# A change to a kernel

A Trainium2 kernel in raw Bass. Each change is traced through the code before it is run; then its result is given, and at the end why.

## The inputs

From the reference program:

~~~python
kernel_name = 'mk_decoder_preln_d1_seqx_r4_5d173c'
~~~

The reference program's inputs, by name, type and shape:

~~~text
x: float32 [8, 512, 256]
ctx_1024: float32 [8, 64, 256]
L0_attn_Wqa: float32 [256, 64]
L0_attn_Wqb: float32 [64, 256]
L0_attn_Wkva: float32 [256, 32]
L0_attn_Wkvb: float32 [32, 128]
L0_attn_Wout: float32 [256, 256]
L0_attn_bout: float32 [256]
L0_xattn_wq: float32 [256, 1024]
L0_xattn_wk: float32 [256, 1024]
L0_xattn_wv: float32 [256, 1024]
L0_xattn_wo: float32 [1024, 256]
L0_xattn_bo: float32 [256]
L0_xattn_w1: float32 [256, 1024]
L0_xattn_b1: float32 [1024]
L0_xattn_w2: float32 [1024, 256]
L0_xattn_b2: float32 [256]
L0_xattn_ln1_g: float32 [256]
L0_xattn_ln1_b: float32 [256]
L0_xattn_ln2_g: float32 [256]
L0_xattn_ln2_b: float32 [256]
L0_ffn_W1: float32 [1024, 256]
L0_ffn_b1: float32 [1024]
L0_ffn_W2: float32 [256, 1024]
L0_ffn_b2: float32 [256]
~~~

## The kernel

This version passes the check below. Parts that the changes do not touch are left out, as marked.

~~~python
from collections import namedtuple
from contextlib import ExitStack
import numpy as np
import concourse.bass as bass
from concourse import mybir
F32 = mybir.dt.float32
F32R = mybir.dt.float32r
BF16 = mybir.dt.bfloat16
ALU = mybir.AluOpType
ACT = mybir.ActivationFunctionType
AX_X = mybir.AxisListType.X
P = 128
B = 8
S = 512
# ... lines 15 to 23 left out
R = QL + KVL
# ... lines 25 to 27 left out
XT = XI // P
# ... lines 29 to 37 left out
MROWS = 3
# ... lines 39 to 64 left out
def project_phase(nc, a, scr):
    with ExitStack() as ctx:
# ... lines 67 to 70 left out
        def sem(name):
            return ctx.enter_context(nc.semaphore("p1_" + name))
# ... lines 73 to 96 left out
        low = sb("low", [R, 2, S], F32)
# ... lines 98 to 193 left out
        def _(dve):
# ... lines 195 to 216 left out
            for src, n in ((wq, E), (wq_swap, E), (wk, KW), (wk_swap, KW)):
# ... lines 218 to 220 left out
                last = nc.vector.tensor_tensor(wl[:, at:at + n], src[:, :], wh[:, at:at + n].bitcast(F32), ALU.subtract)
# ... lines 222 to 234 left out
            def normalise(k):
                dve.wait_ge(rstd_ready, 1)
                dve.sem_inc(rstd_ready, -1)
                for t in range(TT):
                    last = nc.vector.tensor_scalar(xn[:, k, t, :], x[:, k, t, :], mv[:, k, t, 0:1],
                                                   rstd[:, k, t:t + 1], ALU.subtract, ALU.mult)
                last.then_inc(xn_ready, 1)
                nc.vector.engine_nop().then_inc(x_free, 1)
            def low_part(k):
                dve.wait_ge(low_ready, 1)
                dve.sem_inc(low_ready, -1)
                nc.vector.tensor_tensor(lowl[:, k, :], low[:, k, :], lowh[:, k, :].bitcast(F32), ALU.subtract).then_inc(low_parts, 1)
            def pair(ahead):
                for step in range(RING + 3):
# ... lines 249 to 256 left out
                    if 2 <= step < RING + 2:
# ... lines 258 to 261 left out
                        nc.vector.tensor_tensor(rem[0:rows, n], rot[0:rows, n], part[0][0:rows, n],
                                                ALU.subtract).then_inc(rem_ready, 1)
                    if step >= 3:
# ... lines 265 to 268 left out
                        nc.vector.tensor_tensor(part[2][0:rows, n], rem[0:rows, n], part[1][0:rows, n],
                                                ALU.subtract).then_inc(parts_ready, 1)
# ... lines 271 to 309 left out
        def _(act):
# ... lines 311 to 314 left out
            def transposed(k):
                act.wait_ge(T_ready, 1)
                act.sem_inc(T_ready, -1)
                nc.scalar.activation(xnT[:, k, 0, :], psT[0][:, :], ACT.Copy)
                nc.scalar.activation(xnT[:, k, 1, :], psT[1][:, :], ACT.Copy).then_inc(xnT_ready, 1)
            def low_rank(k):
                act.wait_ge(L_ready, 1)
                act.sem_inc(L_ready, -1)
                nc.scalar.activation(low[:, k, :], low_bank[k][0:R, :], ACT.Copy)
                nc.scalar.activation(lowh[:, k, :], low_bank[k][0:R, :], ACT.Copy).then_inc(low_ready, 1)
            def pair(ahead):
                for step in range(RING + 2):
                    if step < RING:
                        k, u = divmod(step, UNITS)
                        rows = P if u < 2 else KW
                        if u == 0:
# ... lines 331 to 334 left out
                            nc.scalar.activation(v[:, k, :, :, 0:D].rearrange("p g t d -> p t g d"), psV[:, :, :, :],
                                                 ACT.Copy).then_inc(V_free, 1)
# ... lines 337 to 343 left out
                        nc.scalar.activation(part[0][0:rows, step], rot[0:rows, step], ACT.Copy).then_inc(hi_ready, 1)
                    if step == RING and ahead:
                        transposed(1)
                    if step >= 2:
# ... lines 348 to 351 left out
                        nc.scalar.activation(part[1][0:rows, n], rem[0:rows, n], ACT.Copy).then_inc(mid_ready, 1)
# ... lines 353 to 363 left out
        def _(pe):
# ... lines 365 to 379 left out
            def values(k):
                pe.wait_ge(V_free, 1)
                pe.sem_inc(V_free, -1)
                for t in range(TT):
                    last = nc.tensor.matmul(psV[:, t, :, :].rearrange("p g d -> p (g d)"), low[:, k, t * P:(t + 1) * P],
# ... lines 385 to 437 left out
def attend_phase(nc, a, scr, splits, split_sems):
    with ExitStack() as ctx:
# ... lines 440 to 443 left out
        def sem(name):
            return ctx.enter_context(nc.semaphore("p2_" + name))
# ... lines 446 to 463 left out
        stage = [sb(f"stage{i}", [P, SPLIT], F32) for i in range(2)]
# ... lines 465 to 500 left out
        def place(s, turn=True):
            return s + 1 if turn and s >= TURN else s
# ... lines 503 to 599 left out
        def _(pool):
# ... lines 601 to 606 left out
            def split(g):
                rows = mx[:, g * G:(g + 1) * G, :].rearrange("p h t -> p (h t)")
                hi, mid, low = (msplit[:, g, i, :] for i in range(MROWS))
# ... lines 610 to 614 left out
                nc.gpsimd.tensor_tensor(mrem[:, :], rows, hi, ALU.subtract).then_inc(pool_step, 1)
# ... lines 616 to 620 left out
                nc.gpsimd.tensor_tensor(low, mrem[:, :], mid, ALU.subtract).then_inc(split_ready, 1)
# ... lines 622 to 646 left out
        def _(act):
# ... lines 648 to 652 left out
            def out(g):
# ... lines 654 to 657 left out
                nc.scalar.activation(o[:, g % 2, :], psO[:, :], ACT.Copy).then_inc(o_ready, 1)
            def maxima(bank, g):
                act.wait_ge(S_ready, 1)
                act.sem_inc(S_ready, -1)
                nc.scalar.activation(mrows[:, g, :], bank[0:MROWS * NG, 0:P], ACT.Copy).then_inc(exp_done, 1)
                act.drain().then_inc(m_ready, 1)
            def batch(first, has_next):
                for g in range(KVH):
                    turn = g + 1 < KVH or has_next
                    for s, (j, r0, n) in enumerate(SUNITS):
# ... lines 668 to 673 left out
                        nc.scalar.activation(probs[:, g % 2, at:at + n * w], psS[place(s, turn) % SB][:, 0:n * w], ACT.Exp,
# ... lines 675 to 686 left out
        def _(pe):
# ... lines 688 to 732 left out
            WAITED = (KVH - 1) * RING + place(LAST[1]) + 1
            def batch(k, first, has_next):
# ... lines 735 to 744 left out
                for g in range(KVH):
# ... lines 746 to 751 left out
                    for s in range(len(SUNITS)):
                        if turn and s == TURN:
                            maxima(ring(TURN, start), (g + 1) % KVH)
                        score_cols(ring(place(s, turn), start), k, g, s)
                        if rows and s in ROWS_AT:
                            score_rows(*ahead, ROWS_AT.index(s))
                        if s == PV2_AT and (g >= 1 or not first):
                            for j in (2, 3):
                                exps(start - RING + place(LAST[j]) + 1)
                                values(k if g >= 1 else 1 - k, (g - 1) % KVH, j)
                        if s == PV0_AT:
                            exps(start + place(OUT_AT + 1, turn) + 1)
                            values(k, g, 0)
                        if s == PV1_AT:
                            exps(start + place(LAST[1], turn) + 1)
# ... lines 767 to 790 left out
def prepare_phase(nc, a, scr, w, cw):
    with ExitStack() as ctx:
# ... lines 793 to 796 left out
        def sem(name):
            return ctx.enter_context(nc.semaphore("p3_" + name))
# ... lines 799 to 847 left out
        stage = [nh[:, i].bitcast(F32).rearrange("p t n -> p (t n)") for i in range(2)]
# ... lines 849 to 942 left out
        def _(act):
# ... lines 944 to 953 left out
            nc.scalar.activation(w["all_columns"][:, :], psMN[MN_BANKS - 1][:, 0:w["ncols"]], ACT.Copy).then_inc(cols_done, 1)
            act.wait_ge(cols_done, 1)
            act.sem_inc(cols_done, -1)
            for u in units:
# ... lines 958 to 966 left out
                elif u[0] == K_:
# ... lines 968 to 974 left out
                    nc.scalar.activation(k[:, t % 2, cols], tile[:, :], ACT.Copy)
# ... lines 976 to 978 left out
                elif u[0] == V_:
# ... lines 980 to 982 left out
                    nc.scalar.activation(v[:, t % 2, i * S:(i + 1) * S], tile[:, :], ACT.Copy).then_inc(KV_free, 1)
                    if i == 1:
                        act.drain().then_inc(v_ready, 1)
                    if t == 0 and i == 1:
                        act.wait_ge(wo_in, 16)
                        act.sem_inc(wo_in, -16)
                        nc.scalar.activation(woh[:, :, :], wo[:, :, :], ACT.Copy).then_inc(woh_ready, 1)
# ... lines 990 to 992 left out
                elif u[0] == M_:
# ... lines 994 to 997 left out
                    for side in range(2):
                        r = slice(side * XD, (side + 1) * XD)
                        last = nc.scalar.activation(bdh[r, 4 * i:4 * i + 4, r], m[r, :, r], ACT.Copy)
                    last.then_inc(bdh_ready, 1)
                elif u[0] == N_:
# ... lines 1003 to 1011 left out
                    nc.scalar.activation(nh[:, z, 2 * i:2 * i + 2, :].rearrange("p t n -> p (t n)"), tile[:, :],
                                         ACT.Copy).then_inc(nh_ready, 1)
        @block.vector
        def _(dve):
# ... lines 1016 to 1033 left out
            def ternary(tile, i, cc, nn):
# ... lines 1035 to 1041 left out
                nc.vector.scalar_tensor_tensor(out=tern, in0=stage[i], scalar=half[:, 0:1], in1=tern,
                                               op0=ALU.is_gt, op1=ALU.subtract).then_inc(tern_ready, 1)
# ... lines 1044 to 1059 left out
            for t in range(NTILE):
                last = nc.vector.tensor_scalar(cx[:, t, :], cx[:, t, :], mv[:, t, 0:1], rstd[:, t:t + 1], ALU.subtract, ALU.mult)
            last.then_inc(cn_ready, 1)
            for u in units:
                tile = bank[u][0]
                if u[0] == C_:
# ... lines 1066 to 1068 left out
                    nc.vector.tensor_tensor(cnl[:, c, :], cnT[:, c, :], cnh[:, c, :].bitcast(F32), ALU.subtract
# ... lines 1070 to 1074 left out
                elif u[0] == T_:
                    _, i, q = u
                    if i == 0 and q == 0:
# ... lines 1078 to 1080 left out
                        nc.vector.tensor_tensor(wol[:, :, :], wo[:, :, :], woh[:, :, :].bitcast(F32), ALU.subtract).then_inc(wo_parts, 1)
# ... lines 1082 to 1088 left out
                elif u[0] == M_:
# ... lines 1090 to 1093 left out
                    for side in range(2):
                        r = slice(side * XD, (side + 1) * XD)
                        last = nc.vector.tensor_tensor(bdl[r, 4 * i:4 * i + 4, r], m[r, :, r],
                                                       bdh[r, 4 * i:4 * i + 4, r].bitcast(F32), ALU.subtract)
                    last.then_inc(bd_ready, 1)
                    nc.vector.engine_nop().then_inc(MN_free, 1)
                elif u[0] == N_:
# ... lines 1101 to 1104 left out
                    nc.vector.tensor_tensor(nl[:, z, cols, :].rearrange("p t n -> p (t n)"), tile[:, :],
                                            nh[:, z, cols, :].rearrange("p t n -> p (t n)").bitcast(F32), ALU.subtract
# ... lines 1107 to 1170 left out
                                dst, src = tile[:, (y * 2 + c) * P:(y * 2 + c + 1) * P], raw[:, c, (2 * q + y) * P:(2 * q + y + 1) * P]
                            last = nc.tensor.transpose(dst, src, ident[:, :])
                    last.then_inc(ternT_ready, 1)
                elif u[0] == M_:
                    _, t, z, i = u
                    if (z, i) == (0, 0):
                        pe.wait_ge(kn_ready, 1)
                        pe.sem_inc(kn_ready, -1)
                        pe.wait_ge(v_ready, 1)
                        pe.sem_inc(v_ready, -1)
                    rows = slice(z * CTX, (z + 1) * CTX)
                    for y in range(4):
                        cols = slice((4 * i + y) * P, (4 * i + y + 1) * P)
                        last = nc.tensor.matmul(tile[:, y * P:(y + 1) * P], v[rows, t % 2, cols], k[rows, t % 2, cols],
                                                start=True, stop=True)
                    last.then_inc(M_ready, 1)
                elif u[0] == N_:
                    _, t, z, i = u
                    if (t, z, i) == (0, 0, 0):
                        pe.wait_ge(wo_parts, 1)
                        pe.sem_inc(wo_parts, -1)
                    if i % 2 == 0:
                        pe.wait_ge(bd_ready, 1)
                        pe.sem_inc(bd_ready, -1)
                    for y in range(2):
                        x = 2 * i + y
                        dst = tile[:, y * E:(y + 1) * E]
                        nc.tensor.matmul(dst, bdh[:, x, :], woh[:, x, :], start=True, stop=False)
                        nc.tensor.matmul(dst, bdh[:, x, :], wol[:, x, :], start=False, stop=False)
                        last = nc.tensor.matmul(dst, bdl[:, x, :], woh[:, x, :], start=False, stop=True)
                    last.then_inc(N_ready, 1)
            pe.wait_ge(KV_free, KV_BANKS)
            pe.sem_inc(KV_free, -KV_BANKS)
            pe.wait_ge(MN_free, MN_BANKS)
            pe.sem_inc(MN_free, -MN_BANKS)
def mix_phase(nc, a, scr, w, out):
    with ExitStack() as ctx:
        def sb(name, shape, dt):
            return ctx.enter_context(nc.sbuf_tensor("p4_" + name, shape, dt))
        def ps(name, shape):
            return ctx.enter_context(nc.psum_tensor("p4_" + name, shape, F32))
        def sem(name):
            return ctx.enter_context(nc.semaphore("p4_" + name))
        LAG = 3
        SQ = 4
        Q, M, X, T = "query", "mlp", "cross", "ternary"
        Stage = namedtuple("Stage", "name kind first pair")
        QUERY, TERNARY = Stage("query", Q, 0, 0), Stage("ternary", T, 0, 1)
        MLP, CROSS = Stage("mlp", M, 2, 0), Stage("cross", X, 1, 1)
        LAST_CROSS = Stage("last cross", X, 2, 0)
        MLP_6, MLP_7 = Stage("mlp 6", M, 1, 1), Stage("mlp 7", M, 0, 0)
        TERNARY_6, TERNARY_7 = Stage("ternary 6", T, 2, 1), Stage("ternary 7", T, 1, 0)
        ROUND_0, ROUND_1, ROUND = (QUERY, CROSS), (QUERY, MLP, CROSS), (QUERY, TERNARY, MLP, CROSS)
# ... lines 1224 to 1230 stand in the diff
        eps = sb("eps", [P, TT], F32)
        mhalf = sb("mhalf", [P, TT], F32)
        biases = sb("biases", [P, 4, E], F32)
        select = sb("select", [P, XT, 32], F32)
        signs = sb("signs", [P, 4], F32)
        minus = signs[:, 0:1]
        o = sb("o", [P, C, S], F32)
        oh, ol = sb("oh", [P, C, S], F32R), sb("ol", [P, C, S], F32R)
        xin = sb("xin", [P, TT, E], F32)
        x1 = sb("x1", [P, TT, E], F32)
        q0 = sb("q0", [P, TT, E], F32)
        z = sb("z", [P, TT, E], F32)
        base = sb("base", [P, TT, E], F32)
        x1b = sb("x1b", [P, TT, E], F32)
        x2 = sb("x2", [P, TT, E], F32)
        stats = sb("stats", [P, TT, 6], F32)
        mv1, mv2, mv3 = (sb(f"mv{i}", [P, TT, 2], F32) for i in (1, 2, 3))
        var1, var2, var3 = (sb(f"var{i}", [P, TT], F32) for i in (1, 2, 3))
        rstd1, rstd2, rstd3 = (sb(f"rstd{i}", [P, TT], F32) for i in (1, 2, 3))
        both1 = sb("both1", [P, TT], F32)
        feat = sb("feat", [P, C, S], F32)
        fh, fl = sb("fh", [P, C, S], F32R), sb("fl", [P, C, S], F32R)
        bh, bl = sb("bh", [P, C, S], F32R), sb("bl", [P, C, S], F32R)
        th, tl = sb("th", [P, C, S], F32R), sb("tl", [P, C, S], F32R)
        q = sb("q", [P, XT, S], F32)
        sq = sb("sq", [P, SQ, S], F32)
        h = sb("h", [P, LAG, S], F32)
        hh, hl = sb("hh", [P, LAG, S], F32R), sb("hl", [P, LAG, S], F32R)
        nw = [sb(f"n{i}", [P, XT, E], F32R) for i in range(2)]
        n2 = sb("n2", [P, P], F32)
        rh, rs = sb("rh", [P, P], F32R), sb("rs", [P, S], F32R)
        psG = [ps(f"psG{i}", [P, S]) for i in range(LAG)]
        psY = [ps(f"psY{i}", [P, S]) for i in range(4)]
        psT = ps("psT", [P, S])
        sums = psY[2 * S_PAIR]
        const_in = sem("const_in")
        bias_in = sem("bias_in")
        consts = sem("consts")
        xb_ready = sem("xb_ready")
        x2_go = sem("x2_go")
        x2b_ready = sem("x2b_ready")
        act_go = sem("act_go")
        pool_go = sem("pool_go")
        o_in = sem("o_in")
        x_in = sem("x_in")
        ox_free = sem("ox_free")
        n_in = sem("n_in")
        n_free = sem("n_free")
        out_ready = sem("out_ready")
        out_done = sem("out_done")
        step = sem("step")
        pool_step = sem("pool_step")
        o_parts = sem("o_parts")
        var1_ready, var2_ready, var3_ready = (sem(f"var{i}_ready") for i in (1, 2, 3))
        rs1_ready, rs2_ready, rs3_ready = (sem(f"rs{i}_ready") for i in (1, 2, 3))
        q0_ready = sem("q0_ready")
        T_free = sem("T_free")
        x1b_ready = sem("x1b_ready")
        q0b_ready = sem("q0b_ready")
        cross_added = sem("cross_added")
        base_ready = sem("base_ready")
        z_ready = sem("z_ready")
        T_ready = sem("T_ready")
        z_done = sem("z_done")
        z_parts = sem("z_parts")
        q_ready = sem("q_ready")
        sq_ready = sem("sq_ready")
        sq_free = sem("sq_free")
        n2_ready = sem("n2_ready")
        norm_ready = sem("norm_ready")
        rn_ready = sem("rn_ready")
        s_ready = sem("s_ready")
        qn_ready = sem("qn_ready")
        qh_dve, qh_pool = sem("qh_dve"), sem("qh_pool")
        qn_dve, qn_pool = sem("qn_dve"), sem("qn_pool")
        g_ready = sem("g_ready")
        h_ready = sem("h_ready")
        h_parts = sem("h_parts")
        attn_ready = sem("attn_ready")
        mlp_ready = sem("mlp_ready")
        cross_ready = sem("cross_ready")
        ffn_ready = sem("ffn_ready")
        pair_free = [sem(f"pair_free{i}") for i in range(2)]
        bias_rows = ("L0_attn_bout", "L0_xattn_bo", "L0_xattn_b2", "L0_ffn_b2")
        BOUT, BO, B2, FB2 = range(4)
        block = ctx.enter_context(nc.Block())
        @block.sync
        def _(sp):
            def load_o(b):
                for c in range(C):
                    heads = slice(c * H // C, (c + 1) * H // C)
                    sp.dma_start(o[:, c, :], scr["o"][b].rearrange("g (r x) t -> (g r) x t", r=G)[heads, 0:D, :]).then_inc(o_in, 16)
                    sp.dma_start(ol[:, c, :].bitcast(F32), scr["rden"][b, heads, :].unsqueeze(1).broadcast_to([H // C, D, S])
                                 ).then_inc(o_in, 16)
            def load_x(b):
                sp.dma_start(xin[:, :, :], a["x"][b].rearrange("(t p) f -> p t f", p=P)).then_inc(x_in, 16)
            def load_n(b):
                for i in range(2):
                    sp.dma_start(nw[i][:, :, :].rearrange("p t n -> p (t n)").bitcast(F32), scr["n"][b, i]).then_inc(n_in, 16)
            def store(b, rows):
                sp.wait_ge(out_ready, 1)
                sp.sem_inc(out_ready, -1)
                sp.dma_start(out[b].rearrange("(t p) f -> p t f", p=P), rows[:, :, :]).then_inc(out_done, 16)
            def next_n(b):
                sp.wait_ge(n_free, 1)
                sp.sem_inc(n_free, -1)
                load_n(b)
            def next_o(b):
                sp.wait_ge(ox_free, 1)
                sp.sem_inc(ox_free, -1)
                load_o(b)
                load_x(b)
            load_o(0)
            load_x(0)
            sp.dma_start(ident[:, :], a["ident"]).then_inc(const_in, 16)
            for i, name in enumerate(bias_rows):
                sp.dma_start(biases[:, i, :], a[name].unsqueeze(0).broadcast_to([P, E])).then_inc(bias_in, 16)
            sp.dma_start(select[:, :, :].rearrange("p (i t) n -> p i (t n)", i=2), a["selectors"][XT:XT + 2].rearrange("i p m -> p i m")
                         ).then_inc(const_in, 16)
            sp.dma_start(signs[:, :], a["selectors"][XT + 2, :, 0:4]).then_inc(const_in, 16)
            load_n(0)
            next_o(1)
            next_o(2)
            next_n(1)
            next_o(3)
            with sp.Fori(2, B - 2) as b:
                next_n(b)
                store(b - 2, x2)
                next_o(b + 2)
            next_n(B - 2)
            store(B - 4, x2)
            next_n(B - 1)
            store(B - 3, x2)
            store(B - 2, x2)
            store(B - 1, xin)
            sp.wait_ge(out_done, 2 * 16)
        @block.gpsimd
        def _(pool):
            def then(*args):
                nc.gpsimd.tensor_tensor(*args).then_inc(pool_step, 1)
                pool.wait_ge(pool_step, 1)
                pool.sem_inc(pool_step, -1)
            def rsqrt(mv, var, rstd, var_ready, rs_ready):
                pool.wait_ge(var_ready, 1)
                pool.sem_inc(var_ready, -1)
                then(var[:, :], mv[:, :, 1], eps[:, :], ALU.add)
                nc.gpsimd.tensor_tensor(rstd[:, :], var[:, :], mhalf[:, :], ALU.pow).then_inc(rs_ready, 1)
            def rsqrt_twice():
                pool.wait_ge(var1_ready, 1)
                pool.sem_inc(var1_ready, -1)
                then(var1[:, :], mv1[:, :, 1], eps[:, :], ALU.add)
                then(rstd1[:, :], var1[:, :], mhalf[:, :], ALU.pow)
                then(var1[:, :], rstd1[:, :], rstd1[:, :], ALU.mult)
                then(var1[:, :], var1[:, :], mv1[:, :, 1], ALU.mult)
                then(var1[:, :], var1[:, :], eps[:, :], ALU.add)
                then(var1[:, :], var1[:, :], mhalf[:, :], ALU.pow)
                nc.gpsimd.tensor_tensor(both1[:, :], var1[:, :], rstd1[:, :], ALU.mult).then_inc(rs1_ready, 1)
            def biased(dst, src, bias):
                return nc.gpsimd.tensor_tensor(dst[:, :, :], src[:, :, :], biases[:, bias, :].unsqueeze(1).broadcast_to([P, TT, E]), ALU.add)
            def rows_in():
                pool.wait_ge(x_in, 16)
                pool.sem_inc(x_in, -16)
                biased(xin, xin, BOUT).then_inc(xb_ready, 1)
            def low(s):
                pool.wait_ge(qh_pool, 1)
                pool.sem_inc(qh_pool, -1)
                nc.gpsimd.tensor_tensor(hl[:, s, :], h[:, s, :], hh[:, s, :].bitcast(F32), ALU.subtract).then_inc(qn_pool, 1)
            def x2_rows(rows):
                rsqrt(mv3, var3, rstd3, var3_ready, rs3_ready)
                pool.wait_ge(x2_go, 1)
                pool.sem_inc(x2_go, -1)
                biased(rows, rows, FB2).then_inc(x2b_ready, 1)
            def cross_rows(dst):
                pool.wait_ge(cross_added, 1)
                pool.sem_inc(cross_added, -1)
                nc.gpsimd.tensor_tensor(dst[:, :, :], q0[:, :, :], x1b[:, :, :], ALU.add).then_inc(base_ready, 1)
                rsqrt(mv2, var2, rstd2, var2_ready, rs2_ready)
            def q0_rows():
                pool.wait_ge(q0_ready, 1)
                pool.sem_inc(q0_ready, -1)
                biased(q0, q0, BO).then_inc(q0b_ready, 1)
                biased(x1b, x1, B2).then_inc(x1b_ready, 1)
            def lows(stage):
                for m in range(POOL_FROM, XT):
                    low(place(stage, m))
            def round_0():
                rows_in()
                q0_rows()
                rsqrt_twice()
                lows(CROSS)
            def round_1():
                rows_in()
                cross_rows(base)
                q0_rows()
                rsqrt_twice()
                lows(CROSS)
            def round_():
                x2_rows(x2)
                cross_rows(base)
                rows_in()
                q0_rows()
                rsqrt_twice()
                lows(CROSS)
            def last_round():
                x2_rows(x2)
                cross_rows(base)
                q0_rows()
                lows(LAST_CROSS)
                cross_rows(xin)
                x2_rows(x2)
                x2_rows(xin)
            pool.wait_ge(bias_in, 16 * 4)
            pool.sem_inc(bias_in, -(16 * 4))
            rows_in()
            pool.wait_ge(pool_go, 1)
            pool.sem_inc(pool_go, -1)
            rsqrt_twice()
            round_0()
            round_1()
            with pool.Fori(2, B - 1):
                round_()
            last_round()
        @block.scalar
        def _(act):
            def gelu(bias, s, m):
                act.wait_ge(g_ready, 1)
                act.sem_inc(g_ready, -1)
                nc.scalar.activation(h[:, s, :], psG[s][:, :], ACT.Gelu, bias=bias[:, m:m + 1])
                nc.scalar.activation(hh[:, s, :], psG[s][:, :], ACT.Gelu, bias=bias[:, m:m + 1]).then_inc(h_ready, 1)
            def norms():
                act.wait_ge(n2_ready, 1)
                act.sem_inc(n2_ready, -1)
                nc.scalar.activation(n2[:, :], sums[:, 0:P], ACT.Sqrt).then_inc(norm_ready, 1)
            def affine(hi, g, b, c):
                act.wait_ge(T_ready, 1)
                act.sem_inc(T_ready, -1)
                nc.scalar.activation(feat[:, c, :], psT[:, :], ACT.Identity, bias=b[:, c:c + 1], scale=g[:, c:c + 1])
                nc.scalar.activation(hi[:, c, :], psT[:, :], ACT.Identity, bias=b[:, c:c + 1], scale=g[:, c:c + 1]).then_inc(z_done, 1)
                act.drain().then_inc(T_free, 1)
            def plain(hi, c):
                act.wait_ge(T_ready, 1)
                act.sem_inc(T_ready, -1)
                nc.scalar.activation(hi[:, c, :], psT[:, :], ACT.Copy).then_inc(z_done, 1)
            def query(m):
                act.wait_ge(q_ready, 1)
                act.sem_inc(q_ready, -1)
                s = place(QUERY, m)
                nc.scalar.activation(q[:, m, :], psG[s][:, :], ACT.Copy)
                if m >= SQ and m % 2 == 0:
                    act.wait_ge(sq_free, 1)
                    act.sem_inc(sq_free, -1)
                nc.scalar.activation(sq[:, m % SQ, :], psG[s][:, :], ACT.Square).then_inc(sq_ready, 1)
            def cross(stage, m):
                act.wait_ge(qn_ready, 1)
                act.sem_inc(qn_ready, -1)
                s = place(stage, m)
                nc.scalar.activation(hh[:, s, :], h[:, s, :], ACT.Copy).then_inc(qh_dve if m < POOL_FROM else qh_pool, 1)
            def round_0():
                for m in range(XT):
                    query(m)
                norms()
                for m in range(XT):
                    cross(CROSS, m)
                    if m == 5:
                        affine(fh, w["ln1_g"], w["ln1_b"], 0)
                    if m == 7:
                        affine(fh, w["ln1_g"], w["ln1_b"], 1)
            def round_1():
                for m in range(XT):
                    query(m)
                    if m == 4:
                        affine(bh, w["ln2_g"], w["ln2_b"], 0)
                    if m == 6:
                        affine(bh, w["ln2_g"], w["ln2_b"], 1)
                mlp(True)
                for m in range(XT):
                    cross(CROSS, m)
            def queries_and_ternary():
                for m in range(XT):
                    query(m)
                    if m == 2:
                        plain(th, 0)
                    if m == 4:
                        plain(th, 1)
                for m in range(XT):
                    gelu(w["fb1"], place(TERNARY, m), m)
                    if m == 0:
                        norms()
                    if m == 1:
                        affine(bh, w["ln2_g"], w["ln2_b"], 0)
                    if m == 3:
                        affine(bh, w["ln2_g"], w["ln2_b"], 1)
            def mlp(second):
                for m in range(XT):
                    gelu(w["b1"], place(MLP, m), m)
                    if m == 1 and second:
                        norms()
                    if m == 6:
                        affine(fh, w["ln1_g"], w["ln1_b"], 0)
                    if m == 7:
                        affine(fh, w["ln1_g"], w["ln1_b"], 1)
            def round_():
                queries_and_ternary()
                mlp(False)
                for m in range(XT):
                    cross(CROSS, m)
            def last_round():
                queries_and_ternary()
                for m in range(XT):
                    cross(LAST_CROSS, m)
                for m in range(XT):
                    gelu(w["b1"], place(MLP_6, m), m)
                    if m in (4, 6):
                        affine(th, w["ln2_g"], w["ln2_b"], (4, 6).index(m))
                for m in range(XT):
                    gelu(w["b1"], place(MLP_7, m), m)
                    if m in (4, 6):
                        plain(bh, (4, 6).index(m))
                for m in range(XT):
                    gelu(w["fb1"], place(TERNARY_6, m), m)
                    if m in (5, 7):
                        plain(th, (5, 7).index(m))
                for m in range(XT):
                    gelu(w["fb1"], place(TERNARY_7, m), m)
# ... lines 1555 to 1564 left out
        def _(dve):
# ... lines 1566 to 1576 left out
            def o_low():
                nc.vector.tensor_tensor(ol[:, :, :], o[:, :, :], oh[:, :, :].bitcast(F32), ALU.subtract).then_inc(o_parts, 1)
# ... lines 1579 to 1597 left out
            def normalise(dst, src, mv, rstd, tiles):
                for t in tiles:
                    last = nc.vector.tensor_scalar(dst[:, t, :], src[:, t, :], mv[:, t, 0:1], rstd[:, t:t + 1],
                                                   ALU.subtract, ALU.mult)
                return last
            def affine_low(lo, hi, c):
                dve.wait_ge(z_done, 1)
                dve.sem_inc(z_done, -1)
                nc.vector.tensor_tensor(lo[:, c, :], feat[:, c, :], hi[:, c, :].bitcast(F32), ALU.subtract).then_inc(z_parts, 1)
            def plain_low(lo, hi, c):
                dve.wait_ge(z_done, 1)
                dve.sem_inc(z_done, -1)
                nc.vector.tensor_tensor(lo[:, c, :], psT[:, :], hi[:, c, :].bitcast(F32), ALU.subtract).then_inc(z_parts, 1)
                nc.vector.engine_nop().then_inc(T_free, 1)
            def hidden(s):
                dve.wait_ge(h_ready, 1)
                dve.sem_inc(h_ready, -1)
                nc.vector.tensor_tensor(hl[:, s, :], h[:, s, :], hh[:, s, :].bitcast(F32), ALU.subtract).then_inc(h_parts, 1)
# ... lines 1616 to 1632 left out
            def scaled_low(s):
                dve.wait_ge(qh_dve, 1)
                dve.sem_inc(qh_dve, -1)
                nc.vector.tensor_tensor(hl[:, s, :], h[:, s, :], hh[:, s, :].bitcast(F32), ALU.subtract).then_inc(qn_dve, 1)
# ... lines 1637 to 1643 left out
                nc.vector.engine_nop().then_inc(pair_free[stage.pair], 1)
            def x2_rows(stage):
                dve.wait_ge(out_done, 16)
                dve.sem_inc(out_done, -16)
                mlp_rows(stage, x2, base)
            def z3(src):
                dve.wait_ge(rs3_ready, 1)
                dve.sem_inc(rs3_ready, -1)
                normalise(z, src, mv3, rstd3, range(TT)).then_inc(z_ready, 1)
                nc.vector.engine_nop().then_inc(x2_go, 1)
            def attention_added(first):
                if not first:
                    dve.wait_ge(x1b_ready, 1)
                    dve.sem_inc(x1b_ready, -1)
                dve.wait_ge(xb_ready, 1)
                dve.sem_inc(xb_ready, -1)
                dve.wait_ge(attn_ready, 1)
                dve.sem_inc(attn_ready, -1)
                stepped(add_rows(x1, A_PAIR, xin))
                nc.vector.engine_nop().then_inc(pair_free[A_PAIR], 1)
                nc.vector.engine_nop().then_inc(ox_free, 1)
                moments_of(x1, mv1, var1_ready)
            def z1():
                dve.wait_ge(rs1_ready, 1)
                dve.sem_inc(rs1_ready, -1)
                normalise(z, x1, mv1, both1, range(TT)).then_inc(z_ready, 1)
            def q0_rows(first):
                if not first:
                    dve.wait_ge(base_ready, 1)
                    dve.sem_inc(base_ready, -1)
                normalise(q0, x1, mv1, rstd1, range(TT)).then_inc(q0_ready, 1)
            def cross_rows(stage):
                dve.wait_ge(q0b_ready, 1)
                dve.sem_inc(q0b_ready, -1)
                dve.wait_ge(cross_ready, 1)
                dve.sem_inc(cross_ready, -1)
                stepped(add_rows(q0, stage.pair, q0))
                nc.vector.engine_nop().then_inc(pair_free[stage.pair], 1)
                nc.vector.engine_nop().then_inc(n_free, 1)
                nc.vector.engine_nop().then_inc(cross_added, 1)
                moments_of(q0, mv2, var2_ready)
            def z2():
                dve.wait_ge(rs2_ready, 1)
                dve.sem_inc(rs2_ready, -1)
                normalise(z, q0, mv2, rstd2, range(TT)).then_inc(z_ready, 1)
            def output_rows(stage, rows):
                dve.wait_ge(x2b_ready, 1)
                dve.sem_inc(x2b_ready, -1)
                dve.wait_ge(ffn_ready, 1)
                dve.sem_inc(ffn_ready, -1)
                stepped(add_rows(rows, stage.pair, rows))
                nc.vector.engine_nop().then_inc(pair_free[stage.pair], 1)
                nc.vector.engine_nop().then_inc(out_ready, 1)
            def cross(stage, m):
                s = place(stage, m)
                scaled(s, m)
                if m < POOL_FROM:
                    scaled_low(s)
            def round_0():
                q0_rows(True)
                prepare_o()
                inverses()
                norm_blocks()
                attention_added(False)
                for m in range(XT):
                    cross(CROSS, m)
                    if m == 3:
                        z1()
                    if m == 6:
                        affine_low(fl, fh, 0)
                    if m == 7:
                        affine_low(fl, fh, 1)
            def round_1():
                prepare_o()
                cross_rows(CROSS)
                z2()
                for c in range(C):
                    affine_low(bl, bh, c)
                q0_rows(False)
                for m in range(XT):
                    hidden(place(MLP, m))
                    if m == 1:
                        inverses()
                        norm_blocks()
                    mlp(m)
                for m in range(XT):
                    cross(CROSS, m)
            def queries_and_ternary(more):
                x2_rows(MLP)
                moments_of(x2, mv3, var3_ready)
                z3(x2)
                cross_rows(CROSS)
                for c in range(C):
                    plain_low(tl, th, c)
                z2()
                for m in range(XT):
                    hidden(place(TERNARY, m))
                    if more and m < C:
                        divide(m)
                    if m == 2:
                        affine_low(bl, bh, 0)
                    if m == 3:
                        inverses()
                    if m == 4:
                        norm_blocks()
                    if m == 5:
                        affine_low(bl, bh, 1)
                        if more:
                            o_high()
                    if more and m == 6:
                        o_low()
                    if m == 7:
                        q0_rows(False)
# ... lines 1757 to 1765 left out
            def round_():
                queries_and_ternary(True)
                for m in range(XT):
                    hidden(place(MLP, m))
# ... lines 1770 to 1772 left out
                for m in range(XT):
                    cross(CROSS, m)
            def last_round():
                queries_and_ternary(False)
                for m in range(XT):
                    cross(LAST_CROSS, m)
                output_rows(TERNARY, x2)
                for m in range(XT):
                    hidden(place(MLP_6, m))
                    if m == 1:
                        cross_rows(LAST_CROSS)
# ... lines 1784 to 1789 left out
                for m in range(XT):
                    hidden(place(MLP_7, m))
# ... lines 1792 to 1799 left out
                for m in range(XT):
                    hidden(place(TERNARY_6, m))
# ... lines 1802 to 1808 left out
                for m in range(XT):
                    hidden(place(TERNARY_7, m))
# ... lines 1811 to 1833 left out
        def _(pe):
# ... lines 1835 to 1861 left out
                pe.wait_ge(T_free, 1)
                pe.sem_inc(T_free, -1)
                transpose_rows(0)
            def z_second():
                pe.wait_ge(T_free, 1)
                pe.sem_inc(T_free, -1)
                transpose_rows(1)
            def z_split():
                pe.wait_ge(z_parts, C)
                pe.sem_inc(z_parts, -C)
            def attention_rows():
                pe.wait_ge(o_parts, 1)
                pe.sem_inc(o_parts, -1)
                open_rows(A_PAIR)
                for k in range(C):
                    last = rows_of(A_PAIR, oh[:, k, :], ol[:, k, :], *w["wout"], k, k == C - 1)
                last.then_inc(attn_ready, 1)
            def head_sums(j):
                if j == 0:
                    open_rows(S_PAIR)
                for t in (2 * j, 2 * j + 1):
                    for b in range(TB):
                        last = nc.tensor.matmul(sums[32 * b:32 * b + 32, 0:P], select[:, t, :], sq[:, t % SQ, b * P:(b + 1) * P],
                                                start=(t == 0), stop=(t == XT - 1))
                if 2 * j + SQ < XT:
                    last.then_inc(sq_free, 1)
                if j == XT // 2 - 1:
                    last.then_inc(n2_ready, 1)
            def begin(stage, m):
                s = place(stage, m)
                if stage.kind == Q:
                    tile_of(s, fh, fl, *w["wq"], m, q_ready)
                elif stage.kind == M:
                    tile_of(s, *((th, tl) if stage is MLP_7 else (bh, bl)), *w["w1"], m, g_ready)
                elif stage.kind == T:
                    tile_of(s, *((bh, bl) if stage is TERNARY_6 else (th, tl)), w["t1"], None, m, g_ready)
                else:
                    if m == 0:
                        pe.wait_ge(rn_ready, 1)
                        pe.sem_inc(rn_ready, -1)
                    nc.tensor.matmul(psG[s][:, :], w["spread_sel"][:, m, :], rs[:, :], start=True, stop=True).then_inc(s_ready, 1)
            def finish(stage, m):
                s = place(stage, m)
                if stage.kind == Q:
                    pe.wait_ge(sq_ready, 1)
                    pe.sem_inc(sq_ready, -1)
                    if m % 2 == 1:
                        head_sums(m // 2)
                elif stage.kind == M:
                    pe.wait_ge(h_parts, 1)
                    pe.sem_inc(h_parts, -1)
                    if m == 0:
                        open_rows(stage.pair)
                    last = rows_of(stage.pair, hh[:, s, :], hl[:, s, :], *w["w2"], m, m == XT - 1)
                    if m == XT - 1:
                        last.then_inc(mlp_ready, 1)
                elif stage.kind == X:
                    if m < POOL_FROM:
                        pe.wait_ge(qn_dve, 1)
                        pe.sem_inc(qn_dve, -1)
                    else:
                        pe.wait_ge(qn_pool, 1)
                        pe.sem_inc(qn_pool, -1)
                    if m == 0:
                        pe.wait_ge(n_in, 32)
                        pe.sem_inc(n_in, -32)
                        open_rows(stage.pair)
                    last = rows_of(stage.pair, hh[:, s, :], hl[:, s, :], nw[0], nw[1], m, m == XT - 1)
                    if m == XT - 1:
                        last.then_inc(cross_ready, 1)
                else:
                    pe.wait_ge(h_parts, 1)
                    pe.sem_inc(h_parts, -1)
                    if m == 0:
                        open_rows(stage.pair)
                    last = rows_of(stage.pair, hh[:, s, :], hl[:, s, :], w["t2"], None, m, m == XT - 1)
                    if m == XT - 1:
                        last.then_inc(ffn_ready, 1)
            BEGUN = {("query", 2): 0, ("query", 4): 1, ("ternary", 1): 0, ("ternary", 3): 1,
                     ("ternary 6", 5): 0, ("ternary 6", 7): 1}
            BEGUN_1 = {("query", 4): 0, ("query", 6): 1}
            FINISHED = {("mlp", 3): 0, ("mlp", 5): 1, ("mlp 6", 2): 0, ("mlp 6", 4): 1, ("mlp 7", 2): 0, ("mlp 7", 4): 1}
            FINISHED_0 = {("cross", 3): 0, ("cross", 5): 1}
            def transposes(at, key):
                if key in at:
                    if at[key] == 0:
                        z_first()
                    else:
                        z_second()
            def round_(stages, held, begun, finished, drain):
                def close():
                    stage, m = held.pop(0)
                    finish(stage, m)
                    if stage is MLP and m == 0:
                        attention_rows()
                    transposes(finished, (stage.name, m))
                for stage in stages:
                    if stage is CROSS and len(stages) == len(ROUND_0):
                        attention_rows()
                    for m in range(XT):
                        while any(place(*tile) == place(stage, m) for tile in held):
                            close()
                        if m == 0 and stage.kind != X:
                            z_split()
                        begin(stage, m)
                        held.append((stage, m))
                        transposes(begun, (stage.name, m))
                while len(held) > (0 if drain else LAG):
                    close()
            HELD = [(CROSS, m) for m in range(XT - LAG, XT)]
            for i in range(2):
                pe.sem_inc(pair_free[i], 1)
            pe.sem_inc(T_free, 1)
            pe.wait_ge(consts, 1)
            pe.sem_inc(consts, -1)
            attention_rows()
            z_first()
            z_second()
            round_(ROUND_0, [], {}, FINISHED_0, True)
# ... lines 1981 to 2034 left out
def weight_splitter(nc, pool, stage, stage_in, hi_done, lo_done, splits):
# ... lines 2036 to 2042 left out
    def weight(i):
# ... lines 2044 to 2056 left out
        nc.gpsimd.tensor_tensor(lo, staged(i), hi.bitcast(F32), ALU.subtract).then_inc(lo_done, 1)
# ... lines 2058 to 2082 left out
~~~

## The check

Each version is built for the chip and then run in the instruction-level simulator with its race detector on. The run must end, and the outputs must be finite and agree with the reference within bounds. A version can fail by a data race, a semaphore race, a deadlock, NaN or inf, wrong values, a read of memory that it has not written, or a refusal by the build. The simulator fills memory that was never written with NaN and refuses most reads of bytes that still belong to an earlier tile. The race detector takes semaphore waits and drains, with what follows from them, as order. Queue order serves between TensorE's matmuls and transposes, except in the row-tile case below; on another engine it does not order a compute instruction's write after an earlier compute instruction's read, whatever the distance. It also counts as data races, when nothing orders them, two engines on one PSUM bank and 32-partition quadrant, reads included; two matmuls from different row tiles of one tiling mode into one bank and quadrant; and two Pool instructions in which different Q7 cores both read or both write the same 16 partitions, the cores being counted from each operand's start partition. A wait on an engine's compute instruction covers its earlier compute instructions. Most reads of SBUF or PSUM bytes last written under another tensor's name are refused, padding included.

## Change 1, to the kernel above

~~~diff
--- before.py
+++ after.py
@@ -1224,7 +1224,7 @@
         LAST_ROUND = (QUERY, TERNARY, LAST_CROSS, MLP_6, MLP_7, TERNARY_6, TERNARY_7)
         S_PAIR, A_PAIR = 0, 1
         TB = P // 32
-        POOL_FROM = 3
+        POOL_FROM = XT
         def place(stage, m):
             return (stage.first + m) % LAG
         ident = sb("ident", [P, P], F32)
~~~

### Trace

1. The diff has one hunk: `POOL_FROM = 3` becomes `POOL_FROM = XT`. The printed uses are `lows` on Pool, `cross` on ACT, `cross` on DVE and `finish` on PE. It touches `h`, `hh`, `hl` and the semaphores `qh_dve`, `qh_pool`, `qn_dve`, `qn_pool`. No shape or allocation changes.

2. Do all four sites switch together? XT is 8, since the loops test up to m == 7. Pool runs `range(POOL_FROM, XT)`, now empty, against m = 3..7 before. ACT's `qh_dve if m < POOL_FROM else qh_pool` picks `qh_dve` for every m. DVE runs `scaled_low(s)` for every m. PE takes `pe.wait_ge(qn_dve, 1)` for every m. That is eight increments and eight waits per cross stage on each semaphore; `qh_pool` and `qn_pool` get none of either. The counts balance.

3. Does DVE read `h[:, s, :]` before its own `scaled` has landed? The Trainium skill's Vector engine page says that the DRAIN alone does not make a same-engine read-after-write safe. ACT waits `qn_ready`, copies h to hh and increments `qh_dve`; DVE waits on that before the subtract. The body of `scaled` is left out, but the printed m = 0..2 path uses this same chain, and it does not depend on m. The semaphore chain supplies the order.

4. Slot reuse: for CROSS, first = 1, so m = 0 uses slot 1, m = 3 slot 1, m = 6 slot 1, and m = 7 slot 2. Can DVE write `hl[:, 1, :]` for m = 3 while PE still reads m = 0? PE's loop closes the held tile with the same place before `begin(stage, m)`, whose matmul increments `s_ready`. ACT's `hh` also follows that chain. PE's completion covers its earlier matmuls. Closed for m = 3, 6 and 7 alike.

5. What of the next stage? QUERY m = 0 has slot 0, held by cross m = 5 (6 % 3 = 0). PE closes it after `qn_dve`. Later gelu writes to `h` wait on `g_ready`, behind PE's finish and hence behind DVE's read of `h`.

6. Can `qh_dve` be met by a foreign increment? ACT's next increment needs the next `qn_ready`, which DVE issues after consuming the previous `qh_dve`. At most one is outstanding. `qn_dve` may reach 3 at the lag, all from DVE in queue order and with a single waiter; m = 0..2 could already do so.

7. Does the new DVE wait close a cycle in round_0? ACT does cross 5, then affine 0, then cross 6. DVE's low for m = 6 therefore needs affine 0, hence T_ready from PE's `z_first`, run after finishing cross 3. That needs DVE's low 3 and `z1()`, which stands after m == 3 and before m = 4. Its `rs1_ready` comes from Pool's `rsqrt_twice`, fed by `attention_added` before the loop. Low 7 needs ACT's cross 7, before affine 1. `z_second` follows cross 5 and needs T_free from affine 0's drain. DVE's `affine_low(fl, fh, 1)` comes after m = 7. No cycle.

8. Other rounds: the ACT and DVE cross loops contain only `cross`. ACT finishes its MLP affines first, as m = 0 already required. In last_round, LAST_CROSS m = 0 has slot 2, so PE closes TERNARY 5, 6 and 7 first; DVE's `hidden` calls for these precede the loop. MLP_6 m = 0 has slot 1 and closes cross 5. No cycle.

9. Removed Pool waits: lows carried `qh_pool`. Does Pool now run ahead into something? Its next `rows_in` waits `x_in`, whose load follows `ox_free` after DVE consumed `xb_ready`. `cross_rows` waits `cross_added`. The x1b read is ordered after Pool's write of it through `x1b_ready` in `attention_added`, then `cross_added`. Rewriting x1b follows `base_ready`, then `q0_ready`. Rewriting var1 and both1 needs the next `var1_ready`, after DVE took `rs1_ready`. Rewriting var2 and var3 needs new DVE moments, after z2 and z3. In last_round, writing xin follows the second `cross_added`, which needs `q0b_ready`. None of these edges ran through lows.

10. Operands and values: DVE's `hl` subtract is the same expression as Pool's, in SBUF, with all operands starting at partition 0. The DVE form is already in use.

11. The riskiest new access is DVE's write of `hl[:, s, :]` for m >= 3, closed by PE closing the slot before `begin` increments `s_ready`. The extra DVE wait costs time only. The forecast is a pass.

Verdict before the run: it passes the check (chance of passing: 94 in 100).

### Result

The version failed with a data race.

~~~text
RaceCondition: Single-core race (core 0)
READ(p4_x1b) without proper synchronization with prior op WRITE(p4_x1b) which is Pool instruction #509, but this READ is only synchronized with Pool instructions through #508.
Prior Instruction I-7346 :  PL TensorTensor out=[dt.float32@p4_x1b_set:[[1024, 128], [1, 1024]]] in=[dt.float32@p4_x1_set:[[1024, 128], [1, 1024]], dt.float32@p4_biases_set+512:[[1024, 128], [0, 4], [1, 256]]] op=AluOpType.add  update:S[p4_x1b_ready]++1
Current Instruction I-7349 :  PL TensorTensor out=[dt.float32@p4_xin_set:[[1024, 128], [1, 1024]]] in=[dt.float32@p4_q0_set:[[1024, 128], [1, 1024]], dt.float32@p4_x1b_set:[[1024, 128], [1, 1024]]] op=AluOpType.add  update:S[p4_base_ready]++1
~~~

## Trying a fix

The message sets Pool's read of `x1b` (I-7349, into `xin`) against Pool's write of it (I-7346, Pool #509); the read is ordered only through #508. That is `cross_rows(xin)` after `q0_rows` in `last_round`. `biased(q0, q0, BO)` is #508: DVE's `cross_rows` waits its `q0b_ready`, then increments `cross_added`. The later `x1b` write signals only `x1b_ready`. Step 9 relied on `attention_added` to take that, but there are eight increments and seven rounds that consume one; `last_round` consumes none. Before `POOL_FROM = XT`, the order came from `lows(LAST_CROSS)` through `qn_pool`, PE's `cross_ready` and DVE's `cross_added`. A repair can put the write behind a signal that DVE takes. Issuing it before the `q0` addition makes `q0b_ready` cover both, without a new semaphore count.

~~~diff
--- before.py
+++ after.py
@@ -1409,6 +1409,6 @@
                 pool.wait_ge(q0_ready, 1)
                 pool.sem_inc(q0_ready, -1)
+                biased(x1b, x1, B2).then_inc(x1b_ready, 1)
                 biased(q0, q0, BO).then_inc(q0b_ready, 1)
-                biased(x1b, x1, B2).then_inc(x1b_ready, 1)
             def lows(stage):
                 for m in range(POOL_FROM, XT):
~~~

A wait on `q0b_ready` now covers the `x1b` write, and `cross_added` carries that order back to Pool. Both additions need only `q0_ready`; rewriting `x1b` still follows `base_ready`. `attention_added` needs `x1b_ready` only for the `x1` read and the `x1b` write, and `q0` has its own wait. All counts stay. The remaining risk is another edge lost with `lows` in the tail of `last_round`, where some DVE lines are left out; the printed Pool handshakes appear to cover it. Chance of passing: 92 in 100.

The patched version passed the check.

The pass confirms that the swap is enough in the simulator; the patched version was not run on a chip. The patch removes the reported race, which only `last_round` had, keeps the whole change and alters no count. DVE's `cross_rows` now also waits for the `x1b` addition.

## Why change 1 failed

The check's rule decides: on Pool, queue order does not serve, while a wait on an engine's compute instruction covers its earlier compute instructions, not its later ones. The lows had been the later instructions.

On a chip harm is unlikely (not run): the Trainium skill's GPSIMD page places the stale read where a different core wrote the partitions. Here both instructions start at partition 0, so each core reads its own share.

The trace in hindsight. Step 9 went wrong. Its "None of these edges ran through lows" fails in `last_round`, and so does its order for the `x1b` read through `x1b_ready` in `attention_added`. Pool's printed `last_round` has no `rows_in()`, so no `xb_ready` exists there for another `attention_added`. `rows_in` runs 8 times in all, and one of those serves the first attention, which skips `x1b_ready`. Most DVE calls of `attention_added` stand in left-out lines, so the count of seven is taken from these printed Pool calls; the message, with its order only through #508, agrees with it. Following `cross_added` back would have stopped at `q0b_ready`, one instruction too early; the patched version moves the write to the covered side.

Step 8 also miscounts: LAST_CROSS m = 0 has slot 2, so only TERNARY 5 is closed before it. TERNARY 6 and 7 have slots 0 and 1. This does not affect the result.

To carry over. When compute work is moved off an engine, list what later waits on the removed compute instructions' completion semaphores, since that wait also covered the reads and writes of the engine's earlier compute instructions. Recheck each such access in every round, above all in the first and last, where stages may be missing, and find the wait that still covers it; counting increments against waits shows where one is absent.
